# Attention norms turned on TensorE and stored as contiguous rows; LayerNorm statistics of the next batch split and moved earlier on VectorE

A Trainium2 kernel in raw Bass, reviewed for correctness before it was run.

## The reference

~~~python
import numpy as np
import jax
import jax.numpy as jnp
def _softmax(x, axis=-1):
    return jax.nn.softmax(x, axis=axis)
def _gelu(x):
    return jax.nn.gelu(x, approximate=True)
def _silu(x):
    return jax.nn.silu(x)
def _sigmoid(x):
    return jax.nn.sigmoid(x)
def _layernorm(x, axis=-1, eps=1e-05):
    m = jnp.mean(x, axis=axis, keepdims=True)
    v = jnp.var(x, axis=axis, keepdims=True)
    return (x - m) / jnp.sqrt(v + eps)
def _scatter_add(tgt, idx, src, axis=0):
    return tgt.at[idx].add(src)
def _segment_sum(src, seg, n):
    return jax.ops.segment_sum(src, seg, n)
kernel_name = 'mk_flamingo_gated_d1_seqx_r4_583c89'
def setup_inputs(seed: int=0):
    np.random.seed(seed)
    _w = jnp.asarray
    def _rec_inputs():
        import jax
        import jax.numpy as jnp
        _rk = jax.random.key(seed)
        x = -0.0003929 + 0.9999 * jax.random.normal(jax.random.fold_in(_rk, 1), (16, 128, 1024), jnp.float32)
        _lenS = 128 - jax.random.randint(jax.random.fold_in(_rk, 7), (16,), 0, max(1, 128 // 4) + 1, jnp.int32)
        _lenS2 = 128 - jax.random.randint(jax.random.fold_in(_rk, 8), (16,), 0, max(1, 128 // 4) + 1, jnp.int32)
        _ctx_4096P = jax.random.normal(jax.random.fold_in(_rk, 11), (16, 16, 1024), jnp.float32)
        _ctx_4096c = jax.random.dirichlet(jax.random.fold_in(_rk, 511), 0.3 * jnp.ones((16,), jnp.float32), (16, 128))
        _ctx_4096t = jnp.einsum('bsk,bkd->bsd', _ctx_4096c, _ctx_4096P)
        _ctx_4096t = _ctx_4096t * jax.lax.rsqrt(jnp.mean(jnp.square(_ctx_4096t)) + 1e-12) * 0.953939
        ctx_4096 = 2.81802e-05 + 1.00001 * (_ctx_4096t + 0.3 * jax.random.normal(jax.random.fold_in(_rk, 611), (16, 128, 1024), jnp.float32))
        _g = jax.random.normal(jax.random.fold_in(_rk, 9001), (2, 1), jnp.float32)
        _g = jnp.sign(_g) * jnp.maximum(jnp.abs(_g), 1.0) + (_g == 0) * 1.0
        g_xattn = _g[0]
        g_ffn = _g[1]
        return (x, ctx_4096, g_xattn, g_ffn)
    x, ctx_4096, g_xattn, g_ffn = _rec_inputs()
    def _L0_xattn_setup():
        import jax, jax.numpy as jnp
        import numpy as np
        DIM = 128
        HEADS = 8
        DIM_HEAD = 64
        HIDDEN = HEADS * DIM_HEAD
        SCALE = DIM_HEAD ** (-0.5)
        key = jax.random.key(seed)
        ks = jax.random.split(key, 9)
        b, n = (8, 1024)
        std = 1.0 / np.sqrt(DIM)
        return {'q': jax.random.normal(ks[0], (b, DIM, n), jnp.float32), 'k': jax.random.normal(ks[1], (b, DIM, n), jnp.float32), 'v': jax.random.normal(ks[2], (b, DIM, n), jnp.float32), 'Wq': jax.random.normal(ks[3], (HIDDEN, DIM), jnp.float32) * std, 'Wk': jax.random.normal(ks[4], (HIDDEN, DIM), jnp.float32) * std, 'Wv': jax.random.normal(ks[5], (HIDDEN, DIM), jnp.float32) * std, 'Wo': jax.random.normal(ks[6], (DIM, HIDDEN), jnp.float32) * (1.0 / np.sqrt(HIDDEN)), 'bo': jax.random.normal(ks[7], (DIM,), jnp.float32) * 0.01, 'g': jnp.ones((1, DIM, 1), jnp.float32)}
    _L0_xattn_all = _L0_xattn_setup()
    _L0_xattn_in = {k: v for k, v in _L0_xattn_all.items() if k in ('Wq', 'Wk', 'Wv', 'Wo', 'bo', 'g')}
    del _L0_xattn_all
    def _L0_ffn_setup():
        import jax, jax.numpy as jnp
        import numpy as np
        BATCH, SEQ, D = (2, 512, 1024)
        K, TOPK, RANK = (64, 16, 16)
        ALPHA = 32.0
        SCALING = ALPHA / RANK
        key = jax.random.key(seed)
        k1, k2, k3, k4 = jax.random.split(key, 4)
        x = jax.random.normal(k1, (BATCH, SEQ, D), dtype=jnp.float32)
        A = jax.random.normal(k2, (K, RANK, D), dtype=jnp.float32) * 0.02
        B = jax.random.normal(k3, (K, D, RANK), dtype=jnp.float32) * 0.02
        Wr = jax.random.normal(k4, (K, D), dtype=jnp.float32) * 0.02
        return {'x': x, 'A': A, 'B': B, 'Wr': Wr}
    _L0_ffn_all = _L0_ffn_setup()
    _L0_ffn_in = {k: v for k, v in _L0_ffn_all.items() if k in ('A', 'B', 'Wr')}
    del _L0_ffn_all
    return {'x': x, 'ctx_4096': ctx_4096, 'g_xattn': g_xattn, 'g_ffn': g_ffn, 'L0_xattn_Wq': _L0_xattn_in['Wq'], 'L0_xattn_Wk': _L0_xattn_in['Wk'], 'L0_xattn_Wv': _L0_xattn_in['Wv'], 'L0_xattn_Wo': _L0_xattn_in['Wo'], 'L0_xattn_bo': _L0_xattn_in['bo'], 'L0_xattn_g': _L0_xattn_in['g'], 'L0_ffn_A': _L0_ffn_in['A'], 'L0_ffn_B': _L0_ffn_in['B'], 'L0_ffn_Wr': _L0_ffn_in['Wr']}
def reference(x, ctx_4096, g_xattn, g_ffn, L0_xattn_Wq, L0_xattn_Wk, L0_xattn_Wv, L0_xattn_Wo, L0_xattn_bo, L0_xattn_g, L0_ffn_A, L0_ffn_B, L0_ffn_Wr):
    import jax
    import jax.numpy as jnp
    def _L0_xattn_ref(q, k, v, Wq, Wk, Wv, Wo, bo, g):
        import jax, jax.numpy as jnp
        import numpy as np
        DIM = 128
        HEADS = 8
        DIM_HEAD = 64
        HIDDEN = HEADS * DIM_HEAD
        SCALE = DIM_HEAD ** (-0.5)
        b = q.shape[0]
        qh = jnp.einsum('bcn,oc->bon', q, Wq).reshape(b, HEADS, DIM_HEAD, -1)
        kh = jnp.einsum('bcn,oc->bon', k, Wk).reshape(b, HEADS, DIM_HEAD, -1)
        vh = jnp.einsum('bcn,oc->bon', v, Wv).reshape(b, HEADS, DIM_HEAD, -1)
        qh = jax.nn.softmax(qh, axis=-2) * SCALE
        kh = jax.nn.softmax(kh, axis=-1)
        context = jnp.einsum('bhdn,bhen->bhde', kh, vh)
        out = jnp.einsum('bhde,bhdn->bhen', context, qh)
        out = out.reshape(b, HIDDEN, -1)
        out = jnp.einsum('bcn,oc->bon', out, Wo) + bo[None, :, None]
        norm = jnp.maximum(jnp.sqrt(jnp.sum(out * out, axis=1, keepdims=True)), 1e-12)
        return out / norm * g * np.sqrt(DIM)
    def _L0_ffn_ref(x, A, B, Wr):
        import jax, jax.numpy as jnp
        import numpy as np
        BATCH, SEQ, D = (2, 512, 1024)
        K, TOPK, RANK = (64, 16, 16)
        ALPHA = 32.0
        SCALING = ALPHA / RANK
        prefix = x.shape[:-1]
        xf = x.reshape(-1, x.shape[-1])
        N = xf.shape[0]
        scores = xf @ Wr.T
        top_vals, top_idx = jax.lax.top_k(scores, TOPK)
        gates = jax.nn.softmax(top_vals, axis=-1)
        G = jnp.zeros((N, K), xf.dtype).at[jnp.arange(N)[:, None], top_idx].set(gates)
        h = jnp.einsum('nd,krd->nkr', xf, A)
        out = jnp.einsum('nkr,kdr->nd', h * G[:, :, None], B)
        return (out * SCALING).reshape(*prefix, -1)
    x = x + jnp.tanh(g_xattn[0]) * _L0_xattn_ref(_layernorm(x, axis=-1), ctx_4096, ctx_4096, L0_xattn_Wq, L0_xattn_Wk, L0_xattn_Wv, L0_xattn_Wo, L0_xattn_bo, L0_xattn_g)
    x = x + jnp.tanh(g_ffn[0]) * _L0_ffn_ref(_layernorm(x, axis=-1), L0_ffn_A, L0_ffn_B, L0_ffn_Wr)
    return x
_drawn_inputs = setup_inputs
def setup_inputs(seed=0):
    import zlib
    import numpy as np
    out = dict(_drawn_inputs(seed))
    spreads = {'L0_xattn_g': (1.0, 0.2)}
    factors = {}
    for name, (base, spread) in spreads.items():
        noise = np.random.default_rng([zlib.crc32(name.encode()), seed]).standard_normal(out[name].shape)
        drawn = base * np.exp(spread * noise) if base else spread * noise
        out[name] = jnp.asarray(drawn.astype(out[name].dtype))
    for name, factor in factors.items():
        out[name] = (out[name] * factor).astype(out[name].dtype)
    return out
~~~

## The kernel before

This version passed the check below.

Parts that the change does not touch are left out, as marked.

~~~python
import concourse.bass as bass
from concourse import mybir
from contextlib import ExitStack
import math
def flamingo_layer(nc, x, ctx, ctxT, g_xattn, g_ffn, WqT, WkT, Wv, WoT, bo, g, AT, BT, WrT, u_dram, rn_dram, out):
    f32 = mybir.dt.float32
    f32r = mybir.dt.float32r
    i32 = mybir.dt.int32
    ALU = mybir.AluOpType
    ACT = mybir.ActivationFunctionType
    AX = mybir.AxisListType
    NB, C, N = x.shape
    P = 128
    HD = WqT.shape[1]
    DH = 64
    H = HD // DH
    CH = HD // P
    BK = N // P
    HF = N // 512
    DC, KC, KR = AT.shape[0], BT.shape[0], AT.shape[2]
    NW = DC + KC
    E = WrT.shape[1] // DC
    R = KR // E
    SCALING = 32.0 / R
    LN_EPS = 1e-5
    MIN_SS = 1e-24
    NEG = -3.0e38
    MAGIC = 1597463007
    NEWTON = 3
    NCH = 3 + 2 * NEWTON
    NRT = 1 + 3 * NEWTON
    FIRST = NB - 3
    SLOTS = 4
    TOP = 11
# ... lines 35 to 44 left out
    def first_root(y, s):
        return nc.vector.tensor_scalar(y.bitcast(i32), s.bitcast(i32), -0.5, float(MAGIC), ALU.mult, ALU.add)
    def inv_std(dve, k, var, y, s, h, t, sem_, base):
        if k == 1:
            dve.wait_ge(sem_, base + 1)
# ... lines 50 to 63 left out
    with outer:
        def small(name, shape, dt=f32):
            return outer.enter_context(nc.sbuf_tensor(name, shape, dt))
        def sem(name):
            return outer.enter_context(nc.semaphore(name))
        ARENA = 21760
# ... lines 70 to 81 left out
        krec = small("krec", [P, CH])
        qmax = small("qmax", [P, 2, 2 * H], f32r)
        qsum = small("qsum", [P, 4, 2 * H])
        qrec = small("qrec", [P, 4, 2 * H])
        bn = small("bn", [P, HF, 6])
        mv = small("mv", [P, 2])
        std_s, std_h, rstd, std_t = (small("std_s", [P, 1]), small("std_h", [P, 1]), small("rstd", [P, 1]),
                                     small("std_t", [P, 1]))
        nbias = small("nbias", [P, 1])
        ss = small("ss", [P, NB * BK])
        rn = small("rn", [P, NB * BK])
        rn_t = small("rn_t", [P, NB * BK])
        bn2 = small("bn2", [P, 2, 6])
        mv2 = small("mv2", [P, 2])
        s1, h1, y1, t1 = small("s1", [P, 1]), small("h1", [P, 1]), small("y1", [P, 1]), small("t1", [P, 1])
        nb1 = small("nb1", [P, 1])
        neg_top = small("neg_top", [P, 1])
        gsum = small("gsum", [P, 1])
        grec = small("grec", [P, 1])
        top8 = small("top8", [P, 2, 8])
        w_raw = [at(2 * n, name, [P, HD]) for n, name in enumerate(("wk_raw", "wq_raw", "wv_raw", "wo_raw"))]
        cx = [at(32, "ctx_hi", [P, N], f32r), at(36, "ctx_lo", [P, N], f32r)]
        wk = [at(40, "wk_hi", [P, HD], f32r), at(42, "wk_lo", [P, HD], f32r)]
        xs = [at(44, "xn_hi", [P, N], f32r), at(48, "xn_lo", [P, N], f32r)]
        wq = [at(52, "wq_hi", [P, HD], f32r), at(54, "wq_lo", [P, HD], f32r)]
# ... lines 107 to 109 left out
        x_in = at(72, "x_in", [P, N])
        ekT = [at(76, "ekT_hi", [P, BK, HD], f32r), at(92, "ekT_lo", [P, BK, HD], f32r)]
        qT = [at(108, "qT_hi", [P, CH, N], f32r), at(124, "qT_lo", [P, CH, N], f32r)]
        cT = [at(140, "ctxT_hi", [P, BK, C], f32r), at(144, "ctxT_lo", [P, BK, C], f32r)]
        ctxT_in = at(148, "ctxT_in", [P, N])
        qe = at(152, "qe", [P, 4, 2 * HD])
# ... lines 116 to 141 left out
        ps = outer.enter_context(nc.psum_tensor("ps", [P, 8, 512], f32))
# ... lines 143 to 145 left out
        wk_loaded, wq_loaded, wvo_loaded, g_loaded, wr_loaded, a_loaded = (
            sem("wk_loaded"), sem("wq_loaded"), sem("wvo_loaded"), sem("g_loaded"), sem("wr_loaded"), sem("a_loaded"))
        b_loaded = [sem(f"b_loaded{k}") for k in range(KC)]
        id_ready, ones_ready = sem("id_ready"), sem("ones_ready")
        w_hi, w_lo = sem("w_hi"), sem("w_lo")
        fold_done, fold_hi, fold_lo = sem("fold_done"), sem("fold_hi"), sem("fold_lo")
        tanh_done, gcol_done, gf_done = sem("tanh_done"), sem("gcol_done"), sem("gf_done")
        ctx_loaded, ctxT_loaded, x_loaded = sem("ctx_loaded"), sem("ctxT_loaded"), sem("x_loaded")
        ctx_hi, ctx_lo, xn_hi, xn_lo = sem("ctx_hi"), sem("ctx_lo"), sem("xn_hi"), sem("xn_lo")
        stats_step, std_step, nbias_done, xn_done = (
            sem("stats_step"), sem("std_step"), sem("nbias_done"), sem("xn_done"))
        k_mm, k_max, k_exp, k_T, k_hi, k_lo, k_rec = (
            sem("k_mm"), sem("k_max"), sem("k_exp"), sem("k_T"), sem("k_hi"), sem("k_lo"), sem("k_rec"))
        q_mm, q_max, q_shift, q_exp, q_half, q_sum, q_rec, q_norm, q_T, q_hi, q_lo = (
            sem("q_mm"), sem("q_max"), sem("q_shift"), sem("q_exp"), sem("q_half"), sem("q_sum"),
            sem("q_rec"), sem("q_norm"), sem("q_T"), sem("q_hi"), sem("q_lo"))
        c_hi, c_lo = sem("c_hi"), sem("c_lo")
        kc_mm, kc_hi, kc_lo = sem("kc_mm"), sem("kc_hi"), sem("kc_lo")
        m_mm, m_scaled, m_hi, m_lo = sem("m_mm"), sem("m_scaled"), sem("m_hi"), sem("m_lo")
        o_mm, o_sq, o_out, ss_mm, ss_read, rn_step = (
            sem("o_mm"), sem("o_sq"), sem("o_out"), sem("ss_mm"), sem("ss_read"), sem("rn_step"))
        u_stored, rn_stored = sem("u_stored"), sem("rn_stored")
        fw_hi, fw_lo_dve, fw_lo_pool = sem("fw_hi"), sem("fw_lo_dve"), sem("fw_lo_pool")
        xr_loaded = [sem(f"xr_loaded{n}") for n in range(SLOTS)]
        u_loaded = [sem(f"u_loaded{n}") for n in range(2)]
        rn_loaded = [sem(f"rn_loaded{n}") for n in range(2)]
        u_done, x2_done = sem("u_done"), sem("x2_done")
        out_stored = [sem("out_stored0"), sem("out_stored1")]
        stats2_step, std2_step, nb1_done, y_done = (
            sem("stats2_step"), sem("std2_step"), sem("nb1_done"), sem("y_done"))
        y_T, y_full, y_hi, y_lo = sem("y_T"), sem("y_full"), sem("y_hi"), sem("y_lo")
        sc_mm, top_step, sc_exp = sem("sc_mm"), sem("top_step"), sem("sc_exp")
        h_mm, hg_done, h_T, h_hi, h_lo = (
            sem("h_mm"), sem("hg_done"), sem("h_T"), sem("h_hi"), sem("h_lo"))
        f_mm, res_done = sem("f_mm"), sem("res_done")
        def run(eng, body):
            body(0, head=True, tail=False, ahead=True)
            body(1, head=True, tail=True, ahead=True)
            with eng.Fori(2, NB - 1) as b:
                body(b, head=True, tail=True, ahead=True)
            body(NB - 1, head=True, tail=True, ahead=False)
            body(NB, head=False, tail=True, ahead=False)
# ... lines 188 to 191 left out
        def wait_weight(eng, t):
            if by_pool(t):
                eng.wait_ge(fw_lo_pool, sum(by_pool(n) for n in range(t + 1)))
            else:
                eng.wait_ge(fw_lo_dve, sum(not by_pool(n) for n in range(t + 1)))
        def weight_part(part, t):
            return aT[part][:, t, :] if t < DC else bT[part][:, t - DC, :]
        def weight_raw(t):
            return a_raw[:, t, :] if t < DC else b_raw[:, t - DC, :]
        block = outer.enter_context(nc.Block())
        @block.sync
        def _(sp):
            def load(dst, src, b, s):
                sp.dma_start(dst, src[bass.ds(b, 1)].rearrange("o p n -> (o p) n")).then_inc(s, 16)
            def store_u(b):
                wait_apart(sp, sp_turns, (o_out, 2 * b + 2))
                sp.dma_start(u_dram[bass.ds(b, 1)].rearrange("o p n -> (o p) n"), osb[:, :]).then_inc(u_stored, 16)
            def store_norms(part, first, last):
                sp.wait_ge(rn_step, NRT * (part + 1))
                with nc.allow_non_contiguous_dma(reason="one norm to a word, in the order of the columns"):
                    sp.dma_start(rn_dram[first:last].rearrange("o (k p) -> p (o k)", p=P),
                                 rn[:, BK * first:BK * last]).then_inc(rn_stored, 16)
            def load_x(b, slot):
                load(x2b[slot][:, :], x, b, xr_loaded[slot])
            def load_attention(b, half):
                load(u_in[half][:, :], u_dram, b, u_loaded[half])
                sp.dma_start(rn_in[half][:, :], rn_dram[bass.ds(b, 1)].broadcast_to([P, N])).then_inc(rn_loaded[half], 16)
            load(ctx_in[:, :], ctx, 0, ctx_loaded)
            load(x_in[:, :], x, 0, x_loaded)
            load(ctxT_in[:, :], ctxT, 0, ctxT_loaded)
            sp.wait_ge(xn_done, 1)
            load(x_in[:, :], x, 1, x_loaded)
            def body(b, head, tail, ahead):
                if ahead:
                    wait_apart(sp, sp_turns, (ctx_lo, 2 * b + 2))
                    load(ctx_in[:, :], ctx, b + 1, ctx_loaded)
                    if not (isinstance(b, int) and b == NB - 2):
                        wait_apart(sp, sp_turns, (xn_done, b + 2))
                        load(x_in[:, :], x, b + 2, x_loaded)
# ... lines 231 to 247 left out
            sp.wait_ge(u_stored, 16 * (NB - 2))
            sp.wait_ge(rn_stored, 16)
            sp.wait_ge(ctx_lo, 2 * NB)
            sp.wait_ge(xn_lo, 2 * NB)
# ... lines 252 to 267 left out
            sp.wait_ge(u_stored, 16 * NB)
            sp.wait_ge(rn_stored, 16 * 2)
            def group(i, last):
                for j in range(SLOTS):
# ... lines 272 to 286 left out
        def _(pool):
            nc.gpsimd.memset(ident[:, :], 0.0).then_inc(id_ready, 1)
            pool.wait_ge(id_ready, 1)
            nc.gpsimd.affine_select(out=ident[:, :], in_=ident[:, :], compare_op=ALU.not_equal,
# ... lines 291 to 318 left out
            def normalise(b, p):
                pool.wait_ge(q_rec, 4 * b + p + 1)
                v = qe[:, p, :].rearrange("p (h d) -> p h d", d=DH)
                w = qrec[:, p, :].unsqueeze(2).broadcast_to([P, 2 * H, DH])
                nc.gpsimd.tensor_tensor(v, v, w, ALU.mult).then_inc(q_norm, 1)
            def lo_weight(t):
                pool.wait_ge(fw_hi, t + 1)
                nc.gpsimd.tensor_tensor(weight_part(1, t), weight_raw(t), weight_part(0, t).bitcast(f32),
                                        ALU.subtract).then_inc(fw_lo_pool, 1)
            def residual(b, j, i):
# ... lines 329 to 331 left out
                nc.gpsimd.tensor_tensor(rn_in[half][:, :], u_in[half][:, :], rn_in[half][:, :],
                                        ALU.mult).then_inc(u_done, 1)
                pool.wait_ge(xr_loaded[slot], 16 * (uses + 1))
                pool.wait_ge(u_done, b + 1)
                nc.gpsimd.tensor_tensor(x2b[slot][:, :], rn_in[half][:, :], x2b[slot][:, :],
                                        ALU.add).then_inc(x2_done, 1)
            def lo_y(b):
                for h in range(2):
                    n = slice(4 * h, 4 * h + 4)
                    pool.wait_ge(y_hi, 2 * b + h + 1)
                    nc.gpsimd.tensor_tensor(yT[1][:, n, :], yf[:, n, :], yT[0][:, n, :].bitcast(f32),
                                            ALU.subtract).then_inc(y_lo, 1)
            def body(b, head, tail, ahead):
                if tail:
                    halve(b - 1, 3)
# ... lines 347 to 384 left out
            lo_weight(14)
            def ffn_body(i, j, nxt, ahead):
                b = SLOTS * i + j
                if nxt:
# ... lines 389 to 399 left out
        def _(act):
# ... lines 401 to 409 left out
            def norm_x(b):
                act.wait_ge(nbias_done, b + 1)
                nc.scalar.activation(xn[:, :], x_in[:, :], ACT.Identity, bias=nbias[:, 0:1],
                                     scale=rstd[:, 0:1]).then_inc(xn_done, 1)
            def hi_ctx(b, h):
                act.wait_ge(ctx_loaded, 16 * (b + 1))
# ... lines 416 to 467 left out
            def hi_kc(b):
                act.wait_ge(kc_mm, b + 1)
                nc.scalar.activation(kc[0][:, :], psX[:, 0, :], ACT.Copy).then_inc(kc_hi, 1)
            def hi_m(b):
                act.wait_ge(m_scaled, 2 * b + 2)
                nc.scalar.activation(mts[0][:, :, :], mt[:, :, :], ACT.Copy).then_inc(m_hi, 1)
            def out_o(b, h):
                if h == 0 and not started(b):
                    act.wait_ge(gcol_done, 2)
                elif h == 0:
                    act.wait_ge(u_stored, 16 * b)
                act.wait_ge(o_mm, 2 * b + h + 1)
                v = slice(512 * h, 512 * h + 512)
                nc.scalar.activation(osq[:, v], psX[:, h, :], ACT.Square, bias=bo_col).then_inc(o_sq, 1)
                nc.scalar.activation(osb[:, v], psX[:, h, :], ACT.Identity, bias=gbo[:, 0:1],
                                     scale=gcol[:, 0:1]).then_inc(o_out, 1)
            def hi_weight(t):
                if t < DC:
# ... lines 486 to 492 left out
                else:
                    act.wait_ge(b_loaded[t - DC], 16)
                    act.wait_ge(o_mm, 2 * NB)
                nc.scalar.activation(weight_part(0, t), weight_raw(t), ACT.Copy).then_inc(fw_hi, 1)
            def normalise(b, slot):
# ... lines 498 to 524 left out
            def exp_scores(b):
                act.wait_ge(top_step, TOP * b + 3)
                nc.scalar.activation(ex[:, :], sc[:, :], ACT.Exp, bias=neg_top[:, 0:1]).then_inc(sc_exp, 1)
            def body(b, head, tail, ahead):
                if tail:
                    exp_q(b - 1, 3)
# ... lines 531 to 616 left out
            for j in range(SLOTS):
                ffn_body(j, j, True, True)
            with act.Fori(1, NB // SLOTS - 1) as i:
                for j in range(SLOTS):
                    ffn_body(SLOTS * i + j, j, True, True)
            for j in range(SLOTS):
                ffn_body(NB - SLOTS + j, j, j < SLOTS - 1, j < SLOTS - 2)
        @block.vector
        def _(dve):
            NS = HF + 1
            def stats(b):
                dve.wait_ge(x_loaded, 16 * (b + 1))
                for h in range(HF):
                    nc.vector.bn_stats(bn[:, h, :], x_in[:, 512 * h:512 * h + 512]).then_inc(stats_step, 1)
                wait_apart(dve, dve_turns, (stats_step, NS * b + HF), *([(xn_done, b)] if started(b) else []))
                nc.vector.bn_aggr(mv[:, :], bn[:, :, :].rearrange("p a b -> p (a b)")).then_inc(stats_step, 1)
                dve.wait_ge(stats_step, NS * b + HF + 1)
                for k in range(NCH):
                    inv_std(dve, k, mv[:, 1:2], rstd[:, :], std_s[:, :], std_h[:, :], std_t[:, :], std_step, NCH * b)
                dve.wait_ge(std_step, NCH * (b + 1))
                nc.vector.tensor_scalar(nbias[:, :], mv[:, 0:1], -1.0, rstd[:, :], ALU.mult,
                                        ALU.mult).then_inc(nbias_done, 1)
            def keep_norms(b):
                dve.wait_ge(ss_mm, b + 1)
                nc.vector.tensor_scalar(ss[:, bass.ds(b * BK, BK)], psX[:, 1, 0:BK], MIN_SS, None,
                                        ALU.max).then_inc(ss_read, 1)
            def root_norms(part, first, last):
                v = slice(BK * first, BK * last)
                dve.wait_ge(ss_read, last)
                first_root(rn[:, v], ss[:, v]).then_inc(rn_step, 1)
                for k in range(1, NRT):
                    dve.wait_ge(rn_step, NRT * part + k)
                    if k % 3 == 1:
                        step = nc.vector.tensor_tensor(rn_t[:, v], rn[:, v], ss[:, v], ALU.mult)
                    elif k % 3 == 2:
                        step = nc.vector.scalar_tensor_tensor(rn_t[:, v], rn_t[:, v], -0.5, rn[:, v], ALU.mult, ALU.mult)
                    else:
                        step = nc.vector.scalar_tensor_tensor(rn[:, v], rn_t[:, v], 1.5, rn[:, v], ALU.add, ALU.mult)
                    step.then_inc(rn_step, 1)
            def max_k(b, j):
                dve.wait_ge(k_mm, 4 * b + j + 1)
                nc.vector.tensor_reduce(kmax[:, j:j + 1], psK, axis=AX.XY, op=ALU.max,
                                        negate=True).then_inc(k_max, 1)
            def max_q(b, p):
                dve.wait_ge(q_mm, 4 * b + p + 1)
                nc.vector.tensor_reduce(qmax[:, p % 2, :], psQ.rearrange("p a (h d) -> p (a h) d", d=DH),
                                        axis=AX.X, op=ALU.max, negate=True).then_inc(q_max, 1)
            def sum_q(b, p):
                dve.wait_ge(q_half, 4 * b + p + 1)
                nc.vector.tensor_reduce(qsum[:, p, :], qhalf[:, p % 2, :].rearrange("p (h d) -> p h d", d=DH // 2),
                                        axis=AX.X, op=ALU.add).then_inc(q_sum, 1)
                dve.wait_ge(q_sum, 4 * b + p + 1)
# ... lines 669 to 685 left out
            def scale_m(b):
# ... lines 687 to 691 left out
                for par in range(2):
                    r = slice(DH * par, DH * par + DH)
                    nc.vector.tensor_tensor(mt[r, :, :], v[r, :, par * P:par * P + P],
                                            krec[r, :].unsqueeze(2).broadcast_to([DH, CH, P]),
                                            ALU.mult).then_inc(m_scaled, 1)
            def lo_weight(t):
                dve.wait_ge(fw_hi, t + 1)
# ... lines 699 to 701 left out
            def stats2(b, slot):
                dve.wait_ge(x2_done, b + 1)
                for h in range(2):
                    nc.vector.bn_stats(bn2[:, h, :], x2b[slot][:, 512 * h:512 * h + 512]).then_inc(stats2_step, 1)
                wait_apart(dve, dve_turns, (stats2_step, NS2 * b + 2), *([(y_done, b)] if started(b) else []))
                nc.vector.bn_aggr(mv2[:, :], bn2[:, :, :].rearrange("p a b -> p (a b)")).then_inc(stats2_step, 1)
                dve.wait_ge(stats2_step, NS2 * b + 3)
                for k in range(NCH):
                    inv_std(dve, k, mv2[:, 1:2], y1[:, :], s1[:, :], h1[:, :], t1[:, :], std2_step, NCH * b)
                dve.wait_ge(std2_step, NCH * (b + 1))
                nc.vector.tensor_scalar(nb1[:, :], mv2[:, 0:1], -1.0, y1[:, :], ALU.mult,
                                        ALU.mult).then_inc(nb1_done, 1)
            def route_step(b, k):
                before = (top_step, TOP * b + k)
# ... lines 716 to 753 left out
            def gated(b, g):
# ... lines 755 to 759 left out
                nc.vector.tensor_tensor(hg[:, 512 * g:512 * g + 512].rearrange("p (e r) -> p e r", r=R),
                                        psH[:, g, :].rearrange("p (e r) -> p e r", r=R),
                                        gate[:, n * g:n * g + n].unsqueeze(2).broadcast_to([P, n, R]),
                                        ALU.mult).then_inc(hg_done, 1)
            def lo_h(b, g):
                dve.wait_ge(h_hi, 2 * b + g + 1)
                nc.vector.tensor_tensor(hT[1][:, 4 * g:4 * g + 4, :], psG.rearrange("p (n c) -> p n c", c=P),
                                        hT[0][:, 4 * g:4 * g + 4, :].bitcast(f32),
                                        ALU.subtract).then_inc(h_lo, 1)
            def result(b, slot, stores):
                for g in range(2):
                    dve.wait_ge(f_mm, 2 * b + g + 1)
                    if g == 0 and started(stores):
                        dve.wait_ge(out_stored[slot % 2], 16 * stores)
                    elif g == 0:
                        dve.wait_ge(u_stored, 16 * NB)
                    v = slice(512 * g, 512 * g + 512)
                    nc.vector.scalar_tensor_tensor(res[:, slot % 2, v], psF[:, g, :], gf[:, 0:1], x2b[slot][:, v],
                                                   ALU.mult, ALU.add).then_inc(res_done, 1)
            stats(0)
            for n, w in enumerate((wk, wq)):
                dve.wait_ge(w_hi, n + 1)
                nc.vector.tensor_tensor(w[1][:, :], w_raw[n][:, :], w[0][:, :].bitcast(f32),
                                        ALU.subtract).then_inc(w_lo, 1)
            def body(b, head, tail, ahead):
                if head and not ahead:
                    root_norms(0, 0, FIRST)
                if not started(b):
                    max_q(b, 0)
                    max_k(b, 1)
                if tail:
                    sum_q(b - 1, 2)
                    sum_q(b - 1, 3)
                if head and started(b):
                    max_q(b, 0)
                if late(b):
                    keep_norms(b - 2)
                if tail and not head:
                    stats2(0, 0)
                    lo_weight(0)
                if tail:
                    lo_kc(b - 1)
                if head and started(b):
                    max_k(b, 1)
                if not started(b):
                    stats(b + 1)
                if tail and not head:
                    lo_q(b - 1, 1)
                if tail:
                    scale_m(b - 1)
                if tail and head:
                    lo_q(b - 1, 1)
                if head:
                    max_q(b, 1)
                    max_k(b, 2)
                    lo_k(b, 0)
                if ahead and started(b):
                    stats(b + 1)
                if head:
                    sum_q(b, 0)
                if tail:
                    lo_q(b - 1, 2)
                if head:
                    max_k(b, 3)
                    max_q(b, 2)
                    lo_k(b, 1)
                    if not started(b):
                        dve.wait_ge(tanh_done, 1)
                        nc.vector.scalar_tensor_tensor(gcol[:, :], g_raw[:, 2:3], math.sqrt(C), gates[:, 0:1],
                                                       ALU.mult, ALU.mult).then_inc(gcol_done, 1)
                        dve.wait_ge(gcol_done, 1)
                        nc.vector.tensor_tensor(gbo[:, :], gcol[:, :], g_raw[:, 3:4],
                                                ALU.mult).then_inc(gcol_done, 1)
                        dve.wait_ge(fold_hi, 2)
                        for par in range(2):
                            nc.vector.scalar_tensor_tensor(wvo[1][:, :, par * P:par * P + P],
                                                           psX[:, par, :].rearrange("p (j o) -> p j o", o=P),
                                                           DH ** -0.5,
                                                           wvo[0][:, :, par * P:par * P + P].bitcast(f32),
                                                           ALU.mult, ALU.subtract).then_inc(fold_lo, 1)
                if tail:
                    lo_q(b - 1, 3)
                if head:
                    dve.wait_ge(k_exp, 4 * b + 4)
                    nc.vector.reciprocal(krec[:, :], ksum[:, :]).then_inc(k_rec, 1)
                if ahead:
                    max_k(b + 1, 0)
                if head:
                    sum_q(b, 1)
                    lo_k(b, 2)
                    lo_q(b, 0)
                    max_q(b, 3)
                    lo_k(b, 3)
            max_k(0, 0)
            run(dve, body)
            for t in (1, 3, 4):
                lo_weight(t)
            keep_norms(NB - 1)
            root_norms(1, FIRST, NB)
            lo_weight(6)
            lo_weight(7)
            dve.wait_ge(gf_done, 1)
            route(0)
            for t in (9, 10):
                lo_weight(t)
            stats2(1, 1)
            for t in (12, 13, 15):
                lo_weight(t)
            def ffn_body(i, slot, nxt, nxt2):
                b = SLOTS * i + slot
                gated(b, 0)
                lo_h(b, 0)
                if nxt2 and started(b):
                    stats2(b + 2, (slot + 2) % SLOTS)
                gated(b, 1)
                lo_h(b, 1)
                if not started(b):
                    stats2(b + 2, 2)
                if nxt:
# ... lines 879 to 888 left out
        def _(pe):
# ... lines 890 to 945 left out
            def tr_q(b, p, before):
                pe.wait_ge(q_norm, 4 * b + p + 1)
                for h in range(2):
                    free_T(before, h)
                    for j in range(CH):
                        w = h * HD + j * P
                        last = nc.tensor.transpose(psT[:, h, j * P:j * P + P], qe[:, p, w:w + P], ident[:, :])
                    last.then_inc(q_T, 1)
            def context(b, half):
                if half == 0:
                    pe.wait_ge(k_lo, 8 * b + 8)
                    pe.wait_ge(c_lo, b + 1)
                    if started(b):
                        pe.wait_ge(o_out, 2 * b)
                    else:
                        pe.wait_ge(fold_lo, 2)
                for n in range(BK // 2 * half, BK // 2 * (half + 1)):
                    last = three_pass(psX[:, 0, :], cT[0][:, n, :], cT[1][:, n, :], ekT[0][:, n, :],
                                      ekT[1][:, n, :], n == 0, n == BK - 1)
                if half == 1:
                    last.then_inc(kc_mm, 1)
            def fold(b):
                pe.wait_ge(kc_lo, b + 1)
                if started(b):
                    pe.wait_ge(ss_read, b)
                for j in range(CH):
                    w = slice(P * j, P * j + P)
                    last = three_pass(psX[:, j // 2, (j % 2) * 2 * P:(j % 2) * 2 * P + 2 * P],
                                      kc[0][:, w], kc[1][:, w], wvo[0][:, j, :], wvo[1][:, j, :], True, True)
                last.then_inc(m_mm, 1)
            def output(b, h, chunks):
                if h == 0:
                    pe.wait_ge(m_lo, b + 1)
                if chunks[0] == 0:
                    pe.wait_ge(q_lo, 8 * b + 4 * h + 4)
                v = slice(512 * h, 512 * h + 512)
                for j in chunks:
                    last = three_pass(psX[:, h, :], mts[0][:, j, :], mts[1][:, j, :], qT[0][:, j, v],
                                      qT[1][:, j, v], j == 0, j == CH - 1)
                if chunks[-1] == CH - 1:
                    last.then_inc(o_mm, 1)
            def square_norms(b):
                pe.wait_ge(ones_ready, 1)
                pe.wait_ge(o_sq, 2 * b + 2)
                pe.wait_ge(o_out, 2 * b + 2)
                for n in range(BK):
                    last = nc.tensor.matmul(psX[:, 1, n:n + 1], osq[:, n * P:n * P + P], ones[:, :],
                                            start=True, stop=True)
                last.then_inc(ss_mm, 1)
            def tr_y(b, half):
                pe.wait_ge(y_done, b + 1)
                if not started(b):
                    pe.wait_ge(q_exp, 4 * NB)
                for h in range(2):
                    if started(b):
                        pe.wait_ge(y_full, 2 * b - 2 + h + 1)
                    for n in range(4):
                        w = (4 * h + n) * P
                        last = nc.tensor.transpose(psY[:, h, n * P:n * P + P], y[half][:, w:w + P], ident[:, :])
                    last.then_inc(y_T, 1)
            def scores(b):
                pe.wait_ge(y_full, 2 * b + 2)
                if started(b):
                    pe.wait_ge(top_step, TOP * (b - 1) + 1)
                else:
                    pe.wait_ge(wr_loaded, 16)
                    pe.wait_ge(o_out, 2 * NB - 1)
                for m in range(DC):
                    last = nc.tensor.matmul(psS, yf[:, m, :], wrT[:, m, :], start=m == 0, stop=m == DC - 1)
                last.then_inc(sc_mm, 1)
            def up(b, g, chunks):
                if g == 0 and chunks[0] == 0:
                    pe.wait_ge(y_lo, 2 * b + 2)
                if started(b):
                    pe.wait_ge(hg_done, 2 * b - 2 + g + 1)
                v = slice(512 * g, 512 * g + 512)
                for m in chunks:
                    last = three_pass(psH[:, g, :], yT[0][:, m, :], yT[1][:, m, :], aT[0][:, m, v], aT[1][:, m, v],
                                      m == 0, m == DC - 1)
                if chunks[-1] == DC - 1:
                    last.then_inc(h_mm, 1)
            def tr_h(b, g):
                pe.wait_ge(hg_done, 2 * b + g + 1)
                if g == 1 or started(b):
                    pe.wait_ge(h_lo, 2 * b + g)
                for n in range(4):
                    w = (4 * g + n) * P
                    last = nc.tensor.transpose(psG[:, n * P:n * P + P], hg[:, w:w + P], ident[:, :])
                last.then_inc(h_T, 1)
            def down(b):
                for part in range(2):
                    pe.wait_ge(h_lo, 2 * b + part + 1)
                    for g in range(2):
                        if part == 0 and started(b):
                            pe.wait_ge(res_done, 2 * b - 2 + g + 1)
                        v = slice(512 * g, 512 * g + 512)
                        for m in range(KC // 2 * part, KC // 2 * (part + 1)):
                            if not started(b) and g == 0:
                                wait_weight(pe, DC + m)
                            last = three_pass(psF[:, g, :], hT[0][:, m, :], hT[1][:, m, :], bT[0][:, m, v],
                                              bT[1][:, m, v], m == 0, m == KC - 1)
                        if part == 1:
                            last.then_inc(f_mm, 1)
            def body(b, head, tail, ahead):
                order = ([("q", b - 1, 1)] * tail
                         + [("k", b, 0)] * head + [("q", b - 1, 2)] * tail + [("k", b, 1)] * head
                         + [("q", b - 1, 3)] * tail + [("k", b, 2), ("q", b, 0), ("k", b, 3)] * head)
                first = ("k", b - 1, 3) if tail else None
                turn = iter([first] + order[:-1])
                if tail:
                    context(b - 1, 0)
                if head:
                    if not started(b):
                        pe.wait_ge(w_lo, 2)
                    mm_q(b, 0)
                if tail:
                    context(b - 1, 1)
                if head:
                    mm_k(b, 1)
                    shift_q(b, 0)
                if tail:
                    tr_q(b - 1, 1, next(turn))
                    if not head:
                        tr_y(0, 0)
                    fold(b - 1)
                if head:
                    mm_q(b, 1)
                    mm_k(b, 2)
                    tr_k(b, 0, next(turn))
                if tail and head:
                    output(b - 1, 0, range(CH // 2))
                if head:
                    shift_q(b, 1)
                    if not started(b):
                        fold_weights()
                if tail:
# ... lines 1082 to 1100 left out
                if head:
# ... lines 1102 to 1106 left out
                    tr_k(b, 3, next(turn))
                if tail and head:
                    square_norms(b - 1)
                if head:
                    shift_q(b, 3)
            pe.wait_ge(id_ready, 3)
            pe.wait_ge(w_lo, 1)
            mm_k(0, 0)
            run(pe, body)
            scores(0)
            for m in range(DC):
                wait_weight(pe, m)
                for g in range(2):
                    up(0, g, [m])
                if m == 1:
                    square_norms(NB - 1)
            def ffn_body(b, half, nxt):
                if started(b):
                    up(b, 0, range(DC))
                if nxt:
                    tr_y(b + 1, 1 - half)
                tr_h(b, 0)
                if started(b):
                    up(b, 1, range(DC))
                if nxt:
                    scores(b + 1)
                tr_h(b, 1)
                down(b)
            ffn_body(0, 0, True)
            with pe.Fori(0, NB // 2 - 1) as i:
                ffn_body(2 * i + 1, 1, True)
                ffn_body(2 * i + 2, 0, True)
            ffn_body(NB - 1, 1, False)
_INS = ["x", "ctx", "ctxT", "g_xattn", "g_ffn", "WqT", "WkT", "Wv", "WoT", "bo", "g", "AT", "BT", "WrT"]
def kernel(**inputs):
# ... lines 1142 to 1170 left out
    for name in _INS:
        v = _np.ascontiguousarray(laid[name])
        arrays[f"in_{name}"] = v
        args.append(nc.dram_tensor(f"in_{name}", v.shape, _mybir.dt.from_np(v.dtype), kind="ExternalInput").ap())
    u_scratch = nc.dram_tensor("u_scratch", x.shape, _mybir.dt.float32, kind="Internal").ap()
    rn_scratch = nc.dram_tensor("rn_scratch", (nb, n), _mybir.dt.float32, kind="Internal").ap()
    out = nc.dram_tensor("out_0", x.shape, _mybir.dt.float32, kind="ExternalOutput").ap()
# ... lines 1178 to 1181 left out
~~~

## The change

The inverse norms sit one to a word across partitions, so storing them took a DMA of four-byte runs. The change transposes each finished part of `rn` through PSUM bank `psX[:, 1]`, copies it to a new tile `rn_rows`, and stores whole 128-word rows. It also splits `stats` into `stats` and `std`, so that the next batch's reciprocal square root is spread between other VectorE work and starts earlier in each trip.

~~~diff
--- before.py
+++ after.py
@@ -90,8 +90,9 @@
         nbias = small("nbias", [P, 1])
         ss = small("ss", [P, NB * BK])
         rn = small("rn", [P, NB * BK])
         rn_t = small("rn_t", [P, NB * BK])
+        rn_rows = small("rn_rows", [P, P])
         bn2 = small("bn2", [P, 2, 6])
         mv2 = small("mv2", [P, 2])
         s1, h1, y1, t1 = small("s1", [P, 1]), small("h1", [P, 1]), small("y1", [P, 1]), small("t1", [P, 1])
         nb1 = small("nb1", [P, 1])
@@ -161,10 +162,11 @@
             sem("q_rec"), sem("q_norm"), sem("q_T"), sem("q_hi"), sem("q_lo"))
         c_hi, c_lo = sem("c_hi"), sem("c_lo")
         kc_mm, kc_hi, kc_lo = sem("kc_mm"), sem("kc_hi"), sem("kc_lo")
         m_mm, m_scaled, m_hi, m_lo = sem("m_mm"), sem("m_scaled"), sem("m_hi"), sem("m_lo")
-        o_mm, o_sq, o_out, ss_mm, ss_read, rn_step = (
-            sem("o_mm"), sem("o_sq"), sem("o_out"), sem("ss_mm"), sem("ss_read"), sem("rn_step"))
+        o_mm, o_sq, o_out, ss_mm, ss_read, rn_step, rn_T, rn_turned = (
+            sem("o_mm"), sem("o_sq"), sem("o_out"), sem("ss_mm"), sem("ss_read"), sem("rn_step"),
+            sem("rn_T"), sem("rn_turned"))
         u_stored, rn_stored = sem("u_stored"), sem("rn_stored")
         fw_hi, fw_lo_dve, fw_lo_pool = sem("fw_hi"), sem("fw_lo_dve"), sem("fw_lo_pool")
         xr_loaded = [sem(f"xr_loaded{n}") for n in range(SLOTS)]
         u_loaded = [sem(f"u_loaded{n}") for n in range(2)]
@@ -206,12 +208,11 @@
             def store_u(b):
                 wait_apart(sp, sp_turns, (o_out, 2 * b + 2))
                 sp.dma_start(u_dram[bass.ds(b, 1)].rearrange("o p n -> (o p) n"), osb[:, :]).then_inc(u_stored, 16)
             def store_norms(part, first, last):
-                sp.wait_ge(rn_step, NRT * (part + 1))
-                with nc.allow_non_contiguous_dma(reason="one norm to a word, in the order of the columns"):
-                    sp.dma_start(rn_dram[first:last].rearrange("o (k p) -> p (o k)", p=P),
-                                 rn[:, BK * first:BK * last]).then_inc(rn_stored, 16)
+                sp.wait_ge(rn_turned, part + 1)
+                sp.dma_start(rn_dram[first:last].rearrange("o (k p) -> (o k) p", p=P),
+                             rn_rows[0:BK * (last - first), :]).then_inc(rn_stored, 16)
             def load_x(b, slot):
                 load(x2b[slot][:, :], x, b, xr_loaded[slot])
             def load_attention(b, half):
                 load(u_in[half][:, :], u_dram, b, u_loaded[half])
@@ -629,14 +630,18 @@
                 for h in range(HF):
                     nc.vector.bn_stats(bn[:, h, :], x_in[:, 512 * h:512 * h + 512]).then_inc(stats_step, 1)
                 wait_apart(dve, dve_turns, (stats_step, NS * b + HF), *([(xn_done, b)] if started(b) else []))
                 nc.vector.bn_aggr(mv[:, :], bn[:, :, :].rearrange("p a b -> p (a b)")).then_inc(stats_step, 1)
-                dve.wait_ge(stats_step, NS * b + HF + 1)
-                for k in range(NCH):
-                    inv_std(dve, k, mv[:, 1:2], rstd[:, :], std_s[:, :], std_h[:, :], std_t[:, :], std_step, NCH * b)
-                dve.wait_ge(std_step, NCH * (b + 1))
-                nc.vector.tensor_scalar(nbias[:, :], mv[:, 0:1], -1.0, rstd[:, :], ALU.mult,
-                                        ALU.mult).then_inc(nbias_done, 1)
+            def std(b, steps):
+                for k in steps:
+                    if k == 0:
+                        dve.wait_ge(stats_step, NS * b + HF + 1)
+                    if k < NCH:
+                        inv_std(dve, k, mv[:, 1:2], rstd[:, :], std_s[:, :], std_h[:, :], std_t[:, :], std_step, NCH * b)
+                    else:
+                        dve.wait_ge(std_step, NCH * (b + 1))
+                        nc.vector.tensor_scalar(nbias[:, :], mv[:, 0:1], -1.0, rstd[:, :], ALU.mult,
+                                                ALU.mult).then_inc(nbias_done, 1)
             def keep_norms(b):
                 dve.wait_ge(ss_mm, b + 1)
                 nc.vector.tensor_scalar(ss[:, bass.ds(b * BK, BK)], psX[:, 1, 0:BK], MIN_SS, None,
                                         ALU.max).then_inc(ss_read, 1)
@@ -652,8 +657,13 @@
                         step = nc.vector.scalar_tensor_tensor(rn_t[:, v], rn_t[:, v], -0.5, rn[:, v], ALU.mult, ALU.mult)
                     else:
                         step = nc.vector.scalar_tensor_tensor(rn[:, v], rn_t[:, v], 1.5, rn[:, v], ALU.add, ALU.mult)
                     step.then_inc(rn_step, 1)
+            def turn_norms(part, rows):
+                dve.wait_ge(rn_T, part + 1)
+                if part > 0:
+                    dve.wait_ge(rn_stored, 16 * part)
+                nc.vector.tensor_copy(rn_rows[0:rows, :], psX[0:rows, 1, 0:P]).then_inc(rn_turned, 1)
             def max_k(b, j):
                 dve.wait_ge(k_mm, 4 * b + j + 1)
                 nc.vector.tensor_reduce(kmax[:, j:j + 1], psK, axis=AX.XY, op=ALU.max,
                                         negate=True).then_inc(k_max, 1)
@@ -776,8 +786,9 @@
                     v = slice(512 * g, 512 * g + 512)
                     nc.vector.scalar_tensor_tensor(res[:, slot % 2, v], psF[:, g, :], gf[:, 0:1], x2b[slot][:, v],
                                                    ALU.mult, ALU.add).then_inc(res_done, 1)
             stats(0)
+            std(0, range(NCH + 1))
             for n, w in enumerate((wk, wq)):
                 dve.wait_ge(w_hi, n + 1)
                 nc.vector.tensor_tensor(w[1][:, :], w_raw[n][:, :], w[0][:, :].bitcast(f32),
                                         ALU.subtract).then_inc(w_lo, 1)
@@ -788,22 +799,32 @@
                     max_q(b, 0)
                     max_k(b, 1)
                 if tail:
                     sum_q(b - 1, 2)
+                if ahead and started(b):
+                    stats(b + 1)
+                if tail:
                     sum_q(b - 1, 3)
                 if head and started(b):
                     max_q(b, 0)
                 if late(b):
                     keep_norms(b - 2)
+                if head and not ahead:
+                    turn_norms(0, BK * FIRST)
+                if ahead and started(b):
+                    std(b + 1, range(5))
                 if tail and not head:
                     stats2(0, 0)
                     lo_weight(0)
                 if tail:
                     lo_kc(b - 1)
                 if head and started(b):
                     max_k(b, 1)
+                if ahead and started(b):
+                    std(b + 1, range(5, NCH + 1))
                 if not started(b):
                     stats(b + 1)
+                    std(b + 1, range(NCH + 1))
                 if tail and not head:
                     lo_q(b - 1, 1)
                 if tail:
                     scale_m(b - 1)
@@ -812,11 +833,8 @@
                 if head:
                     max_q(b, 1)
                     max_k(b, 2)
                     lo_k(b, 0)
-                if ahead and started(b):
-                    stats(b + 1)
-                if head:
                     sum_q(b, 0)
                 if tail:
                     lo_q(b - 1, 2)
                 if head:
@@ -855,8 +873,9 @@
             for t in (1, 3, 4):
                 lo_weight(t)
             keep_norms(NB - 1)
             root_norms(1, FIRST, NB)
+            turn_norms(1, BK * (NB - FIRST))
             lo_weight(6)
             lo_weight(7)
             dve.wait_ge(gf_done, 1)
             route(0)
@@ -967,8 +986,10 @@
             def fold(b):
                 pe.wait_ge(kc_lo, b + 1)
                 if started(b):
                     pe.wait_ge(ss_read, b)
+                if isinstance(b, int) and b == NB - 2:
+                    pe.wait_ge(rn_turned, 1)
                 for j in range(CH):
                     w = slice(P * j, P * j + P)
                     last = three_pass(psX[:, j // 2, (j % 2) * 2 * P:(j % 2) * 2 * P + 2 * P],
                                       kc[0][:, w], kc[1][:, w], wvo[0][:, j, :], wvo[1][:, j, :], True, True)
@@ -991,8 +1012,13 @@
                 for n in range(BK):
                     last = nc.tensor.matmul(psX[:, 1, n:n + 1], osq[:, n * P:n * P + P], ones[:, :],
                                             start=True, stop=True)
                 last.then_inc(ss_mm, 1)
+            def tr_norms(part, first, last):
+                pe.wait_ge(rn_step, NRT * (part + 1))
+                pe.wait_ge(ss_read, NB - 2 if part == 0 else NB)
+                nc.tensor.transpose(psX[0:BK * (last - first), 1, 0:P], rn[:, BK * first:BK * last],
+                                    ident[:, :]).then_inc(rn_T, 1)
             def tr_y(b, half):
                 pe.wait_ge(y_done, b + 1)
                 if not started(b):
                     pe.wait_ge(q_exp, 4 * NB)
@@ -1027,8 +1053,10 @@
             def tr_h(b, g):
                 pe.wait_ge(hg_done, 2 * b + g + 1)
                 if g == 1 or started(b):
                     pe.wait_ge(h_lo, 2 * b + g)
+                else:
+                    pe.wait_ge(rn_turned, 2)
                 for n in range(4):
                     w = (4 * g + n) * P
                     last = nc.tensor.transpose(psG[:, n * P:n * P + P], hg[:, w:w + P], ident[:, :])
                 last.then_inc(h_T, 1)
@@ -1059,8 +1087,10 @@
                         pe.wait_ge(w_lo, 2)
                     mm_q(b, 0)
                 if tail:
                     context(b - 1, 1)
+                if head and not ahead:
+                    tr_norms(0, 0, FIRST)
                 if head:
                     mm_k(b, 1)
                     shift_q(b, 0)
                 if tail:
@@ -1119,8 +1149,10 @@
                 for g in range(2):
                     up(0, g, [m])
                 if m == 1:
                     square_norms(NB - 1)
+                if m == 6:
+                    tr_norms(1, FIRST, NB)
             def ffn_body(b, half, nxt):
                 if started(b):
                     up(b, 0, range(DC))
                 if nxt:
~~~

## The check

The check is the build for the chip, then a run in the instruction-level simulator with its race detector on. The run must end, and the outputs must be finite and agree with the reference within bounds. The ways it can end:

A. it passes
B. a data race: two accesses to the same memory (SBUF, PSUM or DRAM) that nothing orders, a PSUM bank conflict among them
C. a semaphore race: a wait that different increments can meet, or an increment or clear that is not ordered with a wait and can change what the wait sees
D. deadlock or hang: instructions wait on each other for ever, whether the build finds the cycle, the simulator stops, or the run times out
E. NaN or inf turns up in an output or on the way
F. wrong values: finite, but they differ from the reference by more than the check allows
G. a read of memory that was never written or still holds another tile's data, or an access out of bounds
H. the build refuses the kernel: no space, an operand or instruction that the hardware rules do not allow, or a check of the builder such as low-precision accumulation
I. the chip stops the program with an error

## The review, before the run

Sizes: NB=16, BK=8, FIRST=13, DC=8, NRT=10, NCH=9. Part 0 turns 104 columns and part 1 turns 24.

**Layout.** `rn[p, 8*o+k]` transposed gives row `8*o+k`, column `p`. That matches `"o (k p) -> (o k) p"`. Shapes [104,128] and [24,128] fit `rn_rows` and one bank. The operands are f32, as in the other transposes with `ident`.

**Part 0, PSUM bank 1.**
- The last writer is `square_norms(13)`, at the end of PE trip 14. Its reader is `keep_norms(13)`, in DVE trip 15.
- `tr_norms(0)` waits `ss_read` ≥ 14 and `rn_step` ≥ 10, so it follows both that read and the roots.
- The next writer is `fold(14)`, which waits `rn_turned` ≥ 1. The `isinstance` test holds because trip 15 is called with a Python int.
- `context(14)` and the `kc` readers use bank 0. The Trainium skill's PSUM page makes the bank and the 32-partition quadrant the unit of collision, so they are apart.

**Part 0, order.** On DVE, `root_norms(0)`, `max_q(15,0)`, `keep_norms(13)` and `turn_norms(0)` all come before `lo_kc(14)`. PE passes `mm_q(15,0)` and `context(14,1)` before `tr_norms(0)`. Nothing in DVE up to that point needs a later PE instruction. No cycle.

**`rn_rows` reuse.** `turn_norms(1)` waits `rn_stored` ≥ 16. The second store needs `rn_turned` ≥ 2, which follows that wait. So the 16 can only come from the first DMA.

**`stats`/`std` split.**
- Steps 0–4 and 5–9 cover the nine steps and `nbias` once each.
- `mv` and `rstd` are protected by the `xn_done` wait in `stats`.
- `bn` is protected by the `stats_step` wait at `k == 0`.
- `x_in` for b+1 is requested in SP trip b-1, so the earlier `stats(b + 1)` closes no cycle that is visible.

**Part 1, order. This deserves the least trust.** After `run`, DVE executes in order:
- `for t in (1, 3, 4): lo_weight(t)`
- `keep_norms(NB - 1)`, `root_norms(1, FIRST, NB)`
- `turn_norms(1, BK * (NB - FIRST))`, which waits `rn_T` ≥ 2
- `lo_weight(6)`, `lo_weight(7)`

PE produces the second `rn_T` under `if m == 6`. In that trip it first executes `wait_weight(pe, m)` and both `up(0, g, [6])`.

DVE's own list is 0, 1, 3, 4, 6, 7, 9, 10, 12, 13, 15. Weight 6 is therefore a DVE weight, and Pool has 2, 5, 8, 11, 14. `wait_weight(pe, 6)` asks for `fw_lo_dve` ≥ 5, counting weights 0, 1, 3, 4, 6.

Before `turn_norms(1)`, DVE has issued `lo_weight(0)` in trip 16, then 1, 3 and 4. That is four increments. The fifth is `lo_weight(6)`, which stands behind `turn_norms(1)` in the same in-order queue.

So PE waits for the fifth `fw_lo_dve` before it can reach `tr_norms(1)`, and DVE waits for `tr_norms(1)` before it can give the fifth. No other engine increments `rn_T`, and nothing visible suggests another source of `fw_lo_dve`.

The older neighbour avoids this. `square_norms(NB - 1)` sits at m == 1 and needs two DVE weights, and DVE has done four before `keep_norms(NB - 1)`. At m == 5 the new transpose would need only Pool's weights 2 and 5 and the same four from DVE, so that cycle would be open.

SP would then also stay in `store_norms(1)` at `rn_turned` ≥ 2.

**Other.** `tr_h(0, 0)` waits `rn_turned` ≥ 2 before using `psG`, which protects the bank if it aliases bank 1. Space for 512 more bytes per partition cannot be confirmed, because the allocation lines are left out. Numerics are unchanged, since a transpose only moves values.

Chances: A 2%, B 2%, C 1%, D 91%, E 0.5%, F 0.5%, G 0.5%, H 2%, I 0.5%.

Forecast: D

## The result

The version deadlocked.

~~~text
DeadlockException: Deadlock detected!
simulate(): machine quiescent with 22 timeline(s) still parked — deadlock:
  core 0 I-1234: parked on SemWait { wait: SyncWait { sync_type: semaphore, id: 198, ant_name: Some("top_step"), wait_mode: sem_ge_imm, wait_value: Some(3), wait_reg: None }, receive_overhead_ns: 8 }
  core 0 I-1236: parked on DeviceAcquire { device: Engine { engine: Activation, component: WAIT_STAGE }, role: OTHER, parts: DeviceParts { mask: 65535, mode: 0 } }
  core 0 I-2112: parked on SemWait { wait: SyncWait { sync_type: semaphore, id: 170, ant_name: Some("rn_T"), wait_mode: sem_ge_imm, wait_value: Some(2), wait_reg: None }, receive_overhead_ns: 11 }
  core 0 I-239: parked on SemWait { wait: SyncWait { sync_type: semaphore, id: 171, ant_name: Some("rn_turned"), wait_mode: sem_ge_imm, wait_value: Some(2), wait_reg: None }, receive_overhead_ns: 0 }
  core 0 I-4292: parked on DeviceAcquire { device: Engine { engine: PE, component: WAIT_STAGE }, role: OTHER, parts: DeviceParts { mask: 65535, mode: 0 } }
  core 0 I-4292: parked on SemWait { wait: SyncWait { sync_type: semaphore, id: 175, ant_name: Some("fw_lo_dve"), wait_mode: sem_ge_imm, wait_value: Some(5), wait_reg: None }, receive_overhead_ns: 29 }
  core 0 I-4293: parked on DeviceAcquire { device: Engine { engine: PE, component: WAIT_STAGE }, role: OTHER, parts: DeviceParts { mask: 65535, mode: 0 } }
  core 0 I-4294: parked on DeviceAcquire { device: Engine { engine: PE, component: WAIT_STAGE }, role: OTHER, parts: DeviceParts { mask: 65535, mode: 0 } }
  core 0 I-4295: parked on DeviceAcquire { device: Engine { engine: PE, component: WAIT_STAGE }, role: OTHER, parts: DeviceParts { mask: 65535, mode: 0 } }
  core 0 I-4296: parked on DeviceAcquire { device: Engine { engine: PE, component: WAIT_STAGE }, role: OTHER, parts: DeviceParts { mask: 65535, mode: 0 } }
  core 0 I-4297: parked on DeviceAcquire { device: Engine { engine: PE, component: WAIT_STAGE }, role: OTHER, parts: DeviceParts { mask: 65535, mode: 0 } }
  core 0 I-4299: parked on DeviceAcquire { device: Engine { engine: PE, component: WAIT_STAGE }, role: OTHER, parts: DeviceParts { mask: 65535, mode: 0 } }
  core 0 I-578: parked on SemWait { wait: SyncWait { sync_type: semaphore, id: 174, ant_name: Some("fw_hi"), wait_mode: sem_ge_imm, wait_value: Some(12), wait_reg: None }, receive_overhead_ns: 35 }
  core 0 I-580: parked on DeviceAcquire { device: Engine { engine: Pool, component: WAIT_STAGE }, role: OTHER, parts: DeviceParts { mask: 65535, mode: 0 } }
[cut]
~~~

## The repair

A later version passed the same check. Against the failing version:

~~~diff
--- before.py
+++ after.py
@@ -868,23 +868,23 @@
                     lo_q(b, 0)
                     max_q(b, 3)
                     lo_k(b, 3)
             max_k(0, 0)
             run(dve, body)
             for t in (1, 3, 4):
                 lo_weight(t)
             keep_norms(NB - 1)
             root_norms(1, FIRST, NB)
-            turn_norms(1, BK * (NB - FIRST))
             lo_weight(6)
             lo_weight(7)
             dve.wait_ge(gf_done, 1)
             route(0)
+            turn_norms(1, BK * (NB - FIRST))
             for t in (9, 10):
                 lo_weight(t)
             stats2(1, 1)
             for t in (12, 13, 15):
                 lo_weight(t)
             def ffn_body(i, slot, nxt, nxt2):
                 b = SLOTS * i + slot
                 gated(b, 0)
                 lo_h(b, 0)
@@ -1144,20 +1144,19 @@
             mm_k(0, 0)
             run(pe, body)
             scores(0)
             for m in range(DC):
                 wait_weight(pe, m)
                 for g in range(2):
                     up(0, g, [m])
                 if m == 1:
                     square_norms(NB - 1)
-                if m == 6:
-                    tr_norms(1, FIRST, NB)
+            tr_norms(1, FIRST, NB)
             def ffn_body(b, half, nxt):
                 if started(b):
                     up(b, 0, range(DC))
                 if nxt:
                     tr_y(b + 1, 1 - half)
                 tr_h(b, 0)
                 if started(b):
                     up(b, 1, range(DC))
                 if nxt:
~~~

## Which parts matter

Each of these was run through the same check:

- only the part of the repair at lines 877 to 877 (from `turn_norms(1, BK * (NB - FIRST))`) of the failing version: deadlocked, as before
- only the part of the repair at lines 882 to 882 (from `for t in (9, 10):`) of the failing version: deadlocked, as before
- only the part of the repair at lines 1153 to 1154 (from `if m == 6:`) of the failing version: deadlocked, as before
- the repair without its part at lines 877 to 877 (from `turn_norms(1, BK * (NB - FIRST))`) of the failing version: deadlocked, as before
- the repair without its part at lines 882 to 882 (from `for t in (9, 10):`) of the failing version: deadlocked, as before
- the repair without its part at lines 1153 to 1154 (from `if m == 6:`) of the failing version: passed the check

## Why

The fault is a cycle between VectorE and TensorE over the second part of the norms. It lies in where two new calls were placed among older ones.

**VectorE, in code order after `run(dve, body)`:** `for t in (1, 3, 4): lo_weight(t)`, then `keep_norms(NB - 1)`, `root_norms(1, FIRST, NB)`, `turn_norms(1, BK * (NB - FIRST))`, and only then `lo_weight(6)`. The turn begins with `dve.wait_ge(rn_T, part + 1)`, which is `rn_T` ≥ 2.

**TensorE, in code order at m = 6:** `wait_weight(pe, m)`, two `up(0, g, [m])`, then `tr_norms(1, FIRST, NB)` under `if m == 6:`. That transpose is the only source of the second `rn_T`.

VectorE's visible calls give it weights 0, 1, 3, 4, 6, 7, 9, 10, 12, 13 and 15. So `wait_weight(pe, 6)` asks for the fifth `fw_lo_dve`, from weights 0, 1, 3, 4 and 6. VectorE has issued four when it reaches `turn_norms(1)`: one from `lo_weight(0)` in the last trip of `body`, and three from the loop over 1, 3 and 4. The fifth stands behind its own wait. TensorE waits for that fifth increment, VectorE waits for the transpose behind TensorE's wait, and no other code shown gives either of these increments.

The message shows both ends of the cycle: I-2112 parked on `rn_T` at 2, and I-4292 parked on `fw_lo_dve` at 5. The other parked waits fit as followers:
- `rn_turned` at 2 is `store_norms(1)` on the sync engine. The only other wait for that value, in `tr_h(0, 0)`, lies beyond the point where TensorE stopped.
- `top_step` at 3 matches `exp_scores(0)` on ScalarE. `route(0)`, which stands behind the blocked turn on VectorE, is the natural source of that count.
- `fw_hi` at 12 matches Pool's `lo_weight(11)`. It is starved if ScalarE's remaining weight conversions stand behind `exp_scores(0)`.

**The repair.** The cure is the move of `turn_norms(1, ...)` to after `route(0)`, which needs two parts of the diff: the deletion at line 877 and the insertion at line 882. With these two alone, and `tr_norms` still under `if m == 6:`, the check passed. `lo_weight(6)` now precedes the turn, so the fifth `fw_lo_dve` no longer depends on `rn_T`. This breaks the cycle itself and does not merely quiet the check. The wait for `rn_turned` ≥ 2 in `tr_h(0, 0)` is still met, since the turn precedes `gated(0, 0)` on VectorE.

- Insertion without deletion, with or without the TensorE part, leaves the early turn and its wait in place. Those runs deadlocked.
- Deletion without insertion, again with or without the TensorE part, leaves no second increment of `rn_turned`. `store_norms(1)` and `tr_h(0, 0)` can then never pass. Those runs deadlocked too, by the code for this different reason; their messages are not shown.
- Moving `tr_norms(1, ...)` out of the m loop is not part of the cure. Alone it deadlocked, because `wait_weight(pe, 6)` still comes first; left out of the repair, the check passed.

The split of `stats` and `std`, the part-0 turn and the new store layout are unchanged by the repair and have no share in the fault.

The definitions of `by_pool` and of `route` and part of ScalarE's order are left out. The follower chain through `top_step` and `fw_hi` is therefore inferred. The value 5 in the message confirms the count for weight 6. Placing the transpose at m = 5 would also appear to open the cycle (not run).

## On a chip

A chip would hang too, since both waits are real semaphore waits that no other instruction can satisfy. This rests on the code and on the Trainium skill's PSUM page, which says that VectorE's queue is strict FIFO and that matmuls keep program order, so neither engine could step past its wait.

## The review in hindsight

The review was right in letter and cause. The deciding step was to lay out both engines' orders after `run` and to count the weights with numbers: "Before `turn_norms(1)`, DVE has issued `lo_weight(0)` in trip 16, then 1, 3 and 4. That is four increments. The fifth is `lo_weight(6)`, which stands behind `turn_norms(1)` in the same in-order queue."

It worked out which weights belong to VectorE from that engine's own calls, although the definition of `by_pool` was left out. It arrived at `fw_lo_dve` ≥ 5, the value in the tool's message. Comparing with `square_norms(NB - 1)` at m == 1, which needs only two VectorE weights, showed why the older call was safe and the new one was not.

It also foresaw the sync engine's wait at `rn_turned` ≥ 2. Its own way out, the transpose at m == 5, was not run; the runs show that moving the turn on VectorE is enough.

## What to carry to other kernels

When a new hand-off between two engines is put into existing instruction streams, write out what each engine must execute before its half of the hand-off, including waits inside loops for older semaphores. Count the increments the other engine has issued by the point where it now blocks. If the next increment needed stands behind the new wait in the same in-order queue, and nothing else can supply it, the two engines form a cycle. Moving the blocking consumer past the work that the producer needs is one way to open such a cycle, after which the waits behind the moved consumer have to be checked in the same way: here the check passed with the producer left where it was, while moving only the producer later still deadlocked.
